# A change to a kernel

A Trainium2 kernel in Tile. Each change is traced through the code before it is run; then its result is given, and at the end why.

## The reference

~~~python
import numpy as np
import jax
import jax.numpy as jnp
def _softmax(x, axis=-1):
    return jax.nn.softmax(x, axis=axis)
def _gelu(x):
    return jax.nn.gelu(x, approximate=True)
def _silu(x):
    return jax.nn.silu(x)
def _sigmoid(x):
    return jax.nn.sigmoid(x)
def _layernorm(x, axis=-1, eps=1e-05):
    m = jnp.mean(x, axis=axis, keepdims=True)
    v = jnp.var(x, axis=axis, keepdims=True)
    return (x - m) / jnp.sqrt(v + eps)
def _scatter_add(tgt, idx, src, axis=0):
    return tgt.at[idx].add(src)
def _segment_sum(src, seg, n):
    return jax.ops.segment_sum(src, seg, n)
kernel_name = 'mk_sandwich_d1_jaxref_r4_c14b80'
def setup_inputs(seed: int=0):
    np.random.seed(seed)
    _w = jnp.asarray
    def _L0_attn_setup():
        import jax, jax.numpy as jnp
        import numpy as np
        D_MODEL = 256
        N_HEADS = 16
        HEAD_DIM = D_MODEL // N_HEADS
        MAX_LEN = 512
        BATCH = 2
        SEQ = 512
        key = jax.random.key(seed)
        ks = jax.random.split(key, 10)
        s = 1.0 / np.sqrt(D_MODEL)
        inp = {'x': jax.random.normal(ks[0], (BATCH, SEQ, D_MODEL), dtype=jnp.float32), 'Wq': jax.random.uniform(ks[1], (D_MODEL, D_MODEL), jnp.float32, -s, s), 'bq': jax.random.uniform(ks[2], (D_MODEL,), jnp.float32, -s, s), 'Wk': jax.random.uniform(ks[3], (D_MODEL, D_MODEL), jnp.float32, -s, s), 'bk': jax.random.uniform(ks[4], (D_MODEL,), jnp.float32, -s, s), 'Wv': jax.random.uniform(ks[5], (D_MODEL, D_MODEL), jnp.float32, -s, s), 'bv': jax.random.uniform(ks[6], (D_MODEL,), jnp.float32, -s, s), 'Wo': jax.random.uniform(ks[7], (D_MODEL, D_MODEL), jnp.float32, -s, s), 'bo': jax.random.uniform(ks[8], (D_MODEL,), jnp.float32, -s, s), 'rel_emb': jax.random.normal(ks[9], (MAX_LEN * 2 - 1, HEAD_DIM), dtype=jnp.float32)}
        return inp
    _L0_attn_in = _L0_attn_setup()
    def _L0_ffn_setup():
        import jax, jax.numpy as jnp
        import numpy as np
        B, S, D = (8, 1024, 256)
        E, R, K = (6, 16, 2)
        key = jax.random.key(seed)
        ks = jax.random.split(key, 9)
        sc = 0.02
        return {'x': jax.random.normal(ks[0], (B, S, D), jnp.float32), 'base_W': jax.random.normal(ks[1], (D, D), jnp.float32) * sc, 'base_b': jax.random.normal(ks[2], (D,), jnp.float32) * sc, 'shared_A': jax.random.normal(ks[3], (R, D), jnp.float32) * sc, 'shared_B': jax.random.normal(ks[4], (D, R), jnp.float32) * sc, 'routed_A': jax.random.normal(ks[5], (E, R, D), jnp.float32) * sc, 'routed_B': jax.random.normal(ks[6], (E, D, R), jnp.float32) * sc, 'router_W': jax.random.normal(ks[7], (E, D), jnp.float32) * sc, 'router_b': jax.random.normal(ks[8], (E,), jnp.float32) * sc}
    _L0_ffn_in = _L0_ffn_setup()
    _d = {'L0_attn_x': _L0_attn_in['x'], 'L0_attn_Wq': _L0_attn_in['Wq'], 'L0_attn_bq': _L0_attn_in['bq'], 'L0_attn_Wk': _L0_attn_in['Wk'], 'L0_attn_bk': _L0_attn_in['bk'], 'L0_attn_Wv': _L0_attn_in['Wv'], 'L0_attn_bv': _L0_attn_in['bv'], 'L0_attn_Wo': _L0_attn_in['Wo'], 'L0_attn_bo': _L0_attn_in['bo'], 'L0_attn_rel_emb': _L0_attn_in['rel_emb'], 'L0_ffn_base_W': _L0_ffn_in['base_W'], 'L0_ffn_base_b': _L0_ffn_in['base_b'], 'L0_ffn_shared_A': _L0_ffn_in['shared_A'], 'L0_ffn_shared_B': _L0_ffn_in['shared_B'], 'L0_ffn_routed_A': _L0_ffn_in['routed_A'], 'L0_ffn_routed_B': _L0_ffn_in['routed_B'], 'L0_ffn_router_W': _L0_ffn_in['router_W'], 'L0_ffn_router_b': _L0_ffn_in['router_b']}
    _x0 = _d['L0_attn_x']
    _d['L0_attn_x'] = jax.random.normal(jax.random.fold_in(jax.random.key(seed), 1), (16, 1024, 256), dtype=_x0.dtype)
    del _x0
    return _d
def reference(L0_attn_x, L0_attn_Wq, L0_attn_bq, L0_attn_Wk, L0_attn_bk, L0_attn_Wv, L0_attn_bv, L0_attn_Wo, L0_attn_bo, L0_attn_rel_emb, L0_ffn_base_W, L0_ffn_base_b, L0_ffn_shared_A, L0_ffn_shared_B, L0_ffn_routed_A, L0_ffn_routed_B, L0_ffn_router_W, L0_ffn_router_b):
    def _L0_attn_ref(x, Wq, bq, Wk, bk, Wv, bv, Wo, bo, rel_emb):
        import jax, jax.numpy as jnp
        import numpy as np
        D_MODEL = 256
        N_HEADS = 16
        HEAD_DIM = D_MODEL // N_HEADS
        MAX_LEN = 512
        BATCH = 2
        SEQ = 512
        B, L, _ = x.shape
        def lin(x, W, b):
            return jnp.einsum('bld,ed->ble', x, W) + b
        def split_heads(t):
            return t.reshape(B, L, N_HEADS, HEAD_DIM).transpose(0, 2, 1, 3)
        q = split_heads(lin(x, Wq, bq))
        k = split_heads(lin(x, Wk, bk))
        v = split_heads(lin(x, Wv, bv))
        r = jnp.arange(L)
        idx = r[None, :] - r[:, None] + (MAX_LEN - 1)
        rel = rel_emb[idx]
        qk = jnp.einsum('bhld,bhrd->bhlr', q, k) / np.sqrt(HEAD_DIM)
        qk = qk + jnp.einsum('bhld,lrd->bhlr', q, rel)
        att = jax.nn.softmax(qk, axis=-1)
        out = jnp.einsum('bhlr,bhrd->bhld', att, v)
        out = out.transpose(0, 2, 1, 3).reshape(B, L, D_MODEL)
        return lin(out, Wo, bo)
    def _L0_ffn_ref(x, base_W, base_b, shared_A, shared_B, routed_A, routed_B, router_W, router_b):
        import jax, jax.numpy as jnp
        import numpy as np
        B, S, D = (8, 1024, 256)
        E, R, K = (6, 16, 2)
        base_out = jax.lax.stop_gradient(jnp.einsum('bsi,oi->bso', x, base_W) + base_b)
        shared_out = jnp.einsum('bsr,or->bso', jnp.einsum('bsi,ri->bsr', x, shared_A), shared_B)
        logits = jnp.einsum('bsi,ei->bse', x, router_W) + router_b
        gate = jax.nn.softmax(logits, axis=-1)
        topk_w, topk_i = jax.lax.top_k(gate, K)
        sparse_w = jnp.sum(jax.nn.one_hot(topk_i, E, dtype=gate.dtype) * topk_w[..., None], axis=-2)
        sparse_w = sparse_w / (jnp.sum(sparse_w, axis=-1, keepdims=True) + 1e-06)
        h = jnp.einsum('bsi,eri->bser', x, routed_A)
        routed_outs = jnp.einsum('bser,eor->bseo', h, routed_B)
        routed_out = jnp.einsum('bseo,bse->bso', routed_outs, sparse_w)
        return base_out + shared_out + routed_out
    x = L0_attn_x
    x = x + _layernorm(_L0_attn_ref(_layernorm(x, axis=-1), L0_attn_Wq, L0_attn_bq, L0_attn_Wk, L0_attn_bk, L0_attn_Wv, L0_attn_bv, L0_attn_Wo, L0_attn_bo, L0_attn_rel_emb), axis=-1)
    x = x + _layernorm(_L0_ffn_ref(_layernorm(x, axis=-1), L0_ffn_base_W, L0_ffn_base_b, L0_ffn_shared_A, L0_ffn_shared_B, L0_ffn_routed_A, L0_ffn_routed_B, L0_ffn_router_W, L0_ffn_router_b), axis=-1)
    return x
_drawn_inputs = setup_inputs
def setup_inputs(seed=0):
    import zlib
    import numpy as np
    out = dict(_drawn_inputs(seed))
    spreads = {}
    factors = {}
    for name, (base, spread) in spreads.items():
        noise = np.random.default_rng([zlib.crc32(name.encode()), seed]).standard_normal(out[name].shape)
        drawn = base * np.exp(spread * noise) if base else spread * noise
        out[name] = jnp.asarray(drawn.astype(out[name].dtype))
    for name, factor in factors.items():
        out[name] = (out[name] * factor).astype(out[name].dtype)
    return out
~~~

## The kernel

This version passes the check below. Lines that stand in the diff are not repeated here, as marked.

~~~python
import math
from contextlib import ExitStack
import concourse.bass as bass
import concourse.tile as tile
from concourse import bass_isa, mybir
from concourse.masks import make_identity
from concourse._compat import with_exitstack
F32 = mybir.dt.float32
F16 = mybir.dt.float16
I32 = mybir.dt.int32
AF = mybir.ActivationFunctionType
ALU = mybir.AluOpType
AX = mybir.AxisListType
PSUM = bass.MemoryType.PSUM
DRAM = bass.MemoryType.DRAM
P = 128
L = 1024
D = 256
H = 16
HD = 16
NJ = L // P
# ... lines 22 to 32 stand in the diff
    ctx: ExitStack,
    tc: tile.TileContext,
    x: bass.AP,
    wq: bass.AP,
    wk: bass.AP,
    wqT: bass.AP,
    wkT: bass.AP,
    wvT: bass.AP,
    woT: bass.AP,
    bq: bass.AP,
    bk: bass.AP,
    bv: bass.AP,
    bo: bass.AP,
    eT: bass.AP,
    elast: bass.AP,
    wcatT: bass.AP,
    bcat: bass.AP,
    base_b: bass.AP,
    router_b: bass.AP,
    out: bass.AP,
):
    nc = tc.nc
    NB = x.shape[0]
    cst = ctx.enter_context(tc.tile_pool(name="cst", bufs=1))
    dram = ctx.enter_context(tc.tile_pool(name="dram", bufs=1, space=DRAM))
    ident = cst.tile([P, P], F32, tag="ident", name="ident")
    make_identity(nc, ident)
# ... lines 60 to 72 stand in the diff
    wvs = cst.tile([P, 2, D], F32, tag="wvs", name="wvs")
    wos = cst.tile([P, 2, D], F32, tag="wos", name="wos")
    wcs = cst.tile([P, 2, WCAT], F32, tag="wcs", name="wcs")
    bcs = cst.tile([112, D], F32, tag="bcs", name="bcs")
    bvb = cst.tile([P, D], F32, tag="bvb", name="bvb")
    bob = cst.tile([P, D], F32, tag="bob", name="bob")
# ... lines 79 to 84 stand in the diff
        nc.vector.memset(gp[i][:], -1.0)
        nc.vector.memset(m2[i][:], -2.0)
# ... lines 87 to 94 stand in the diff
        nc.sync.dma_start(wn[:, 2:4, :], wk.rearrange("(c p) d -> p c d", p=P))
        with nc.allow_non_contiguous_dma("small vectors"):
# ... lines 97 to 105 stand in the diff
        nc.sync.dma_start(wcs[:], wcatT.rearrange("(c p) e -> p c e", p=P))
        nc.sync.dma_start(bcs[:], bcat)
        nc.sync.dma_start(bob[:], bcast(bo, D))
        nc.sync.dma_start(bbb[:], bcast(base_b, D))
        nc.sync.dma_start(rbb[:], bcast(router_b, 6))
        bnd = wp.tile([P, 8], F32, tag="bnd", name="bnd")
        nc.vector.tensor_reduce(bnd[:, 0:4], wn[:], AX.X, ALU.add, apply_absolute_value=True)
# ... lines 113 to 120 stand in the diff
        nc.vector.scalar_tensor_tensor(bm[:, 1:2], bm[:, 1:2], 0.25, bnd[:, 4:5], ALU.mult, ALU.add)
        bx = wp.tile([P, 2], F32, tag="bx", name="bx")
        nc.gpsimd.partition_all_reduce(bx[:], bm[:], P, bass_isa.ReduceOp.max)
        nc.vector.tensor_scalar_max(bx[:], bx[:], 2.0 ** -100)
        bi = wp.tile([P, 2], I32, tag="bi", name="bi")
        nc.vector.tensor_single_scalar(bi[:], bx[:].bitcast(I32), 23, ALU.logical_shift_right)
        si = wp.tile([P, 4], I32, tag="si", name="si")
        nc.vector.tensor_scalar(si[:, 0:2], bi[:], -1, 127 + EXP_TOP + 126, ALU.mult, ALU.add)
        nc.vector.tensor_scalar(si[:, 2:4], bi[:], -(EXP_TOP - 1), None, ALU.add)
        nc.vector.tensor_single_scalar(si[:], si[:], 23, ALU.logical_shift_left)
        sf = si[:].bitcast(F32)
        nc.vector.tensor_copy(sc[:, 0:2], sf[:, 0:2])
# ... lines 133 to 148 stand in the diff
    wp = ctx.enter_context(tc.tile_pool(name="wp", bufs=1))
    psd = ctx.enter_context(tc.tile_pool(name="psd", bufs=2, space=PSUM))
# ... lines 151 to 163 stand in the diff
        st = wp.tile([P, 6], F32, tag=tag + "st", name=tag + "st", bufs=2)
        mv = wp.tile([P, 2], F32, tag=tag + "mv", name=tag + "mv", bufs=2)
        rs = wp.tile([P, 1], F32, tag=tag + "rs", name=tag + "rs", bufs=2)
        nc.vector.bn_stats(st[:], src[:])
        nc.vector.bn_aggr(mv[:], st[:])
        nc.gpsimd.tensor_scalar(rs[:], mv[:, 1:2], EPS, None, ALU.add)
        nc.gpsimd.tensor_tensor(rs[:], rs[:], mhalf[:, 0:1], ALU.pow)
        return mv, rs
    def ln_apply(dst, src, st):
        mv, rs = st
        nc.vector.tensor_scalar(dst, src, mv[:, 0:1], rs[:], ALU.subtract, ALU.mult)
    def transposed(src, tag):
# ... lines 176 to 182 stand in the diff
        b, j = divmod(u, NJ)
        xt = wp.tile([P, D], F32, tag="xt", name="xt", bufs=2)
        nc.sync.dma_start(xt[:], x[b, j * P:(j + 1) * P, :])
# ... lines 186 to 192 stand in the diff
        yield
        pm = psm.tile([P, 512], F32, tag="pm", name="pq")
        for i, w in enumerate((wqs, wqs, wks, wks)):
            et = i % 2
# ... lines 197 to 213 stand in the diff
        vt = wp.tile([P, H, VW], F32, tag="vt", name="vt")
# ... lines 215 to 230 stand in the diff
        VT[b, c] = t
# ... lines 232 to 273 stand in the diff
                nc.vector.tensor_copy(dstv, srcv)
# ... lines 275 to 293 stand in the diff
        nc.vector.tensor_reduce(nm[:], pm[0:64, 0:P].rearrange("p (a j) -> p j a", j=32), AX.X, ALU.max,
# ... lines 295 to 303 stand in the diff
    def attend(u, c):
        T = TT.pop((u, c))
        v = VT[u // NJ, c]
# ... lines 307 to 314 stand in the diff
        avs = wp.tile([P, 512], F32, tag="avs", name="avs")
        nc.vector.tensor_copy(avs[:], av[:])
        yield
        pm = psm.tile([P, 512], F32, tag="pm", name="pf")
        for s in range(4):
            nc.tensor.transpose(pm[:, s * P:(s + 1) * P], avs[:, s * P:(s + 1) * P], ident[:])
# ... lines 321 to 338 stand in the diff
        ln_apply(y[:], y[:], st)
        x1 = wp.tile([P, D], F32, tag="x1", name="x1", bufs=2)
        nc.gpsimd.tensor_tensor(x1[:], xo[:], y[:], ALU.add)
# ... lines 342 to 348 stand in the diff
        yield
        pc = psc.tile([P, 512], F32, tag="pc", name="pc")
        for dc in range(2):
            nc.tensor.matmul(pc[:, 0:WCAT], gT[:, dc, :], wcs[:, dc, :], start=(dc == 0), stop=False,
                             skip_group_check=True)
        g = gp[u % 2]
        sm = wp.tile([P, 32], F32, tag="sm", name="sm")
        lg, ge, nmx, ssum = sm[:, 0:6], sm[:, 8:14], sm[:, 14:15], sm[:, 15:16]
        nc.vector.tensor_tensor(lg, pc[:, D + 112:WCAT], rbb[:], ALU.add)
        nc.vector.tensor_reduce(nmx, lg, AX.X, ALU.max, negate=True)
        nc.scalar.activation(ge, lg, AF.Exp, bias=nmx, accum_out=ssum)
        yield
        nc.vector.reciprocal(ssum, ssum)
        nc.vector.tensor_scalar(g[:, 0:6], ge, ssum, None, ALU.mult)
        m8, rp, w6 = sm[:, 16:24], sm[:, 24:32], sm[:, 0:6]
        nc.vector.max(m8, g[:])
        nc.vector.tensor_copy(m2[u % 2][:, 0:2], m8[:, 0:2])
        nc.vector.match_replace(rp, m2[u % 2][:], g[:], 0.0)
        nc.vector.tensor_tensor(w6, g[:, 0:6], rp[:, 0:6], ALU.subtract)
        nc.vector.tensor_reduce(ssum, w6, AX.X, ALU.add)
        nc.vector.tensor_scalar(ssum, ssum, 1e-6, None, ALU.add)
        nc.vector.reciprocal(ssum, ssum)
        hs = wp.tile([P, 7, 16], F32, tag="hs", name="hs")
        nc.scalar.copy(hs[:, 0, :], pc[:, D:D + 16])
        nc.vector.scalar_tensor_tensor(hs[:, 1:7, :], pc[:, D + 16:D + 112].rearrange("p (e r) -> p e r", r=16),
                                       ssum, w6.unsqueeze(2).to_broadcast([P, 6, 16]), ALU.mult, ALU.mult)
        yield
        pt = psm.tile([P, 512], F32, tag="pm", name="ph")
        nc.tensor.transpose(pt[0:112, 0:P], hs[:].rearrange("p e r -> p (e r)"), ident[:])
        hsT = wp.tile([112, P], F32, tag="hsT", name="hsT")
# ... lines 379 to 444 stand in the diff
        base_b=f("base_b"), router_b=f("router_b"),
    )
    return {k: np.ascontiguousarray(v) for k, v in d.items()}
def kernel(**inputs):
    import concourse.bacc as _bacc
    from concourse.bass_utils import run_bass_kernel_spmd as _run
    nc = _bacc.Bacc("TRN2", target_bir_lowering=False, num_devices=1)
    arrays, args = {}, []
    for name, a in layout(**inputs).items():
        arrays[f"in_{name}_dram"] = a
# ... lines 455 to 461 stand in the diff
~~~

## The check

Each version is built for the chip and then run in the instruction-level simulator with its race detector on. The run must end, and the outputs must be finite and agree with the reference within bounds. A version can fail by a data race, a semaphore race, a deadlock, NaN or inf, wrong values, a read of memory that it has not written, or a refusal by the build. The simulator fills memory that was never written with NaN and refuses most reads of bytes that still belong to an earlier tile. Tile gives a tile its slot at its first write; tiles of one tag take their slots in the order in which the code first writes them, while other ready work may be reordered; a deadlock over slots is found when the kernel is built.

## Change 1, to the kernel above

~~~diff
--- before.py
+++ after.py
@@ -22,11 +22,14 @@
 NC = L // P
 VW = HD + 1
 EXP_TOP = 14
-XW = 2047
+XW = 2048
+EW = XW + 8
 WCAT = 374
-TB = 14
+TB = 13
 LAG = 12
-DVE_EVAC = (3, 7)
+QOFF = 3
+DVE_EVAC = (1, 6)
+MANUAL = True
 EPS = 1e-5
 @with_exitstack
 def tile_attn_ffn(
@@ -60,13 +63,15 @@
     sc = cst.tile([P, 8], F32, tag="sc", name="sc")
     mhalf = cst.tile([P, 8], F32, tag="mhalf", name="mhalf")
     nc.gpsimd.memset(mhalf[:], -0.5)
-    etab = cst.tile([112, XW], F16, tag="etab", name="etab")
+    tabA = cst.tile([P, EW], F16, tag="tabA", name="tabA")
+    tabB = cst.tile([P, EW], F16, tag="tabB", name="tabB")
+    mk = cst.tile([P, 2], F16, tag="mk", name="mk")
     def bcast(ap1, n):
         return bass.AP(ap1.tensor, ap1.offset, [[0, P], [1, n]])
     qs, ks, vs = [], [], []
     for b in range(NB):
         qs.append(dram.tile([2, NJ, D, P], F16, tag=f"qs{b}", name=f"qs{b}"))
-        ks.append(dram.tile([2, NC, D, P], F16, tag=f"ks{b}", name=f"ks{b}"))
+        ks.append(dram.tile([2, NC + 3, D, P], F16, tag=f"ks{b}", name=f"ks{b}"))
         vs.append(dram.tile([L, H * VW], F32, tag=f"vs{b}", name=f"vs{b}"))
     wqs = cst.tile([P, 2, D], F32, tag="wqs", name="wqs")
     wks = cst.tile([P, 2, D], F32, tag="wks", name="wks")
@@ -79,6 +84,7 @@
     bbb = cst.tile([P, D], F32, tag="bbb", name="bbb")
     rbb = cst.tile([P, 6], F32, tag="rbb", name="rbb")
     bs = cst.tile([P, 6], F32, tag="bs", name="bs")
+    es = dram.tile([2, 16, XW], F16, tag="es", name="es")
     gp = [cst.tile([P, 8], F32, tag=f"gp{i}", name=f"gp{i}") for i in range(2)]
     m2 = [cst.tile([P, 8], F32, tag=f"m2{i}", name=f"m2{i}") for i in range(2)]
     for i in range(2):
@@ -87,8 +93,8 @@
     with tc.tile_pool(name="init", bufs=1) as wp:
         wn = wp.tile([P, 4, D], F32, tag="wn", name="wn")
         bqk = wp.tile([P, 6], F32, tag="bqk", name="bqk")
-        ef = wp.tile([112, XW], F32, tag="ef", name="ef")
-        nc.gpsimd.memset(ef[:], 0.0)
+        ef = wp.tile([P, XW // 8], F32, tag="ef", name="ef")
+        nc.sync.dma_start(ef[:], eT.rearrange("d (s y) -> (d s) y", s=8))
         nc.sync.dma_start(wqs[:], wqT.rearrange("(c p) e -> p c e", p=P))
         nc.sync.dma_start(wks[:], wkT.rearrange("(c p) e -> p c e", p=P))
         nc.sync.dma_start(wn[:, 0:2, :], wq.rearrange("(c p) d -> p c d", p=P))
@@ -97,9 +103,6 @@
             nc.sync.dma_start(bqk[:, 0:2], bq.rearrange("(c p) -> p c", p=P))
             nc.sync.dma_start(bqk[:, 2:4], bk.rearrange("(c p) -> p c", p=P))
             nc.sync.dma_start(bqk[:, 4:5], elast)
-        for g in range(3):
-            nc.sync.dma_start(ef[16 * g:16 * g + 16, :], eT)
-            nc.sync.dma_start(ef[64 + 16 * g:80 + 16 * g, 1:XW], eT[:, 0:XW - 1])
         nc.sync.dma_start(wvs[:], wvT.rearrange("(c p) e -> p c e", p=P))
         nc.sync.dma_start(bvb[:], bcast(bv, D))
         nc.sync.dma_start(wos[:], woT.rearrange("(c p) e -> p c e", p=P))
@@ -113,8 +116,7 @@
         ab = wp.tile([P, 4], F32, tag="ab", name="ab")
         nc.vector.tensor_reduce(ab[:], bqk[:, 0:4].unsqueeze(2), AX.X, ALU.add, apply_absolute_value=True)
         nc.vector.scalar_tensor_tensor(bnd[:, 0:4], bnd[:, 0:4], 16.0, ab[:], ALU.mult, ALU.add)
-        nc.vector.memset(bnd[:, 4:5], 0.0)
-        nc.vector.tensor_reduce(bnd[0:16, 4:5], ef[0:16, :], AX.X, ALU.max, apply_absolute_value=True)
+        nc.vector.tensor_reduce(bnd[:, 4:5], ef[:], AX.X, ALU.max, apply_absolute_value=True)
         bm = wp.tile([P, 2], F32, tag="bm", name="bm")
         nc.vector.tensor_tensor(bm[:, 0:1], bnd[:, 0:1], bnd[:, 1:2], ALU.max)
         nc.vector.tensor_tensor(bm[:, 1:2], bnd[:, 2:3], bnd[:, 3:4], ALU.max)
@@ -133,16 +135,28 @@
         nc.vector.tensor_tensor(sc[:, 2:3], sf[:, 2:3], sf[:, 3:4], ALU.mult)
         nc.vector.tensor_single_scalar(sc[:, 3:4], sc[:, 1:2], 0.25, ALU.mult)
         sq, sk, ds, sk4 = sc[:, 0:1], sc[:, 1:2], sc[:, 2:3], sc[:, 3:4]
+        nc.vector.tensor_scalar(ef[:], ef[:], sk, None, ALU.mult)
+        eh = wp.tile([P, 2, XW // 8], F16, tag="eh", name="eh")
+        nc.vector.tensor_copy(eh[:, 0, :], ef[:])
+        nc.vector.tensor_tensor(eh[:, 1, :], ef[:], eh[:, 0, :], ALU.subtract)
+        nc.sync.dma_start(es[:].rearrange("t d (s y) -> (d s) t y", s=8), eh[:])
+        nc.vector.memset(tabA[:, 0:8], 0.0)
+        nc.vector.memset(tabB[:, 0:8], 0.0)
+        for tab, rows in ((tabA, ((0, 1), (1, 1), (0, 1), (0, 2), (1, 2), (0, 2), (0, 0), (1, 0))),
+                          (tabB, ((0, 3), (1, 3), (0, 3), (0, 7), (1, 7), (0, 7), (0, 0), (0, 4)))):
+            for g, (hl, sh) in enumerate(rows):
+                nc.sync.dma_start(tab[16 * g:16 * g + 16, sh:sh + XW], es[hl])
+        nc.vector.tensor_scalar(wks[:], wks[:], sk4, None, ALU.mult)
         nc.vector.tensor_scalar(wqs[:], wqs[:], sq, None, ALU.mult)
-        nc.vector.tensor_scalar(wks[:], wks[:], sk4, None, ALU.mult)
         nc.vector.tensor_scalar(bs[:, 0:2], bqk[:, 0:2], sq, None, ALU.mult)
         nc.vector.tensor_scalar(bs[:, 2:4], bqk[:, 2:4], sk4, None, ALU.mult)
-        nc.vector.tensor_scalar(ef[:], ef[:], sk[:112], None, ALU.mult)
-        nc.scalar.copy(etab[:], ef[:])
-        elo = wp.tile([112, XW], F16, tag="elo", name="elo")
-        nc.vector.tensor_tensor(elo[:], ef[:], etab[:], ALU.subtract)
-        nc.sync.dma_start(etab[16:32, :], elo[16:32, :])
-        nc.sync.dma_start(etab[80:96, :], elo[80:96, :])
+        for i in (4, 5):
+            nc.vector.scalar_tensor_tensor(bs[:, i:i + 1], bqk[:, 4:5], sk, bs[:, i - 2:i - 1], ALU.mult, ALU.add)
+        mf = wp.tile([P, 4], F32, tag="mf", name="mf")
+        for i, (lo_, hi_) in enumerate(((0, 48), (96, 112), (48, 96), (112, 128))):
+            nc.vector.tensor_reduce(mf[:, i:i + 1], ident[:, lo_:hi_], AX.X, ALU.add)
+        for i in range(2):
+            nc.vector.tensor_tensor(mk[:, i:i + 1], mf[:, 2 * i:2 * i + 1], mf[:, 2 * i + 1:2 * i + 2], ALU.add)
     tp = ctx.enter_context(tc.tile_pool(name="tp", bufs=TB))
     kp = ctx.enter_context(tc.tile_pool(name="kp", bufs=8))
     qp = ctx.enter_context(tc.tile_pool(name="qp", bufs=1))
@@ -151,13 +165,15 @@
     psa = ctx.enter_context(tc.tile_pool(name="psa", bufs=1, space=PSUM))
     psm = ctx.enter_context(tc.tile_pool(name="psm", bufs=2, space=PSUM))
     psc = ctx.enter_context(tc.tile_pool(name="psc", bufs=1, space=PSUM))
-    qc = [qp.tile([112, 2, 8, P], F16, tag=f"qc{i}", name=f"qc{i}") for i in range(2)]
-    qz = [qp.tile([112, 64, 2, H], F16, tag=f"qz{i}", name=f"qz{i}") for i in range(2)]
+    qc = [qp.tile([96, 2, 8, P], F16, tag=f"qc{i}", name=f"qc{i}") for i in range(2)]
+    qa = [qp.tile([P, 32, 3, H], F16, tag=f"qa{i}", name=f"qa{i}") for i in range(2)]
+    qb = [qp.tile([P, 16, 4, H], F16, tag=f"qb{i}", name=f"qb{i}") for i in range(2)]
     av = psa.tile([P, 512], F32, tag="av", name="av")
     nc.vector.memset(av[:], 0.0)
     for i in range(2):
         nc.gpsimd.memset(qc[i][:], 0.0)
-        nc.gpsimd.memset(qz[i][:], 0.0)
+        nc.gpsimd.memset(qa[i][:], 0.0)
+        nc.gpsimd.memset(qb[i][:], 0.0)
     nms = dram.tile([NB * NJ, 2048], F32, tag="nms", name="nms")
     NU = NB * NJ
     def ln_stats(src, tag):
@@ -176,7 +192,7 @@
         pt = psm.tile([P, 512], F32, tag="pm", name="pt")
         for dc in range(2):
             nc.tensor.transpose(pt[:, dc * P:(dc + 1) * P], src[:, dc * P:(dc + 1) * P], ident[:])
-        dst = wp.tile([P, 2, P], F32, tag=tag, name=tag)
+        dst = wp.tile([P, 2, P], F32, tag="w", name=tag, bufs=6)
         nc.scalar.copy(dst[:].rearrange("p c k -> p (c k)"), pt[:, 0:2 * P])
         return dst
     def qkv(u):
@@ -186,7 +202,7 @@
         yield
         st = ln_stats(xt, "a")
         yield
-        ht = wp.tile([P, D], F32, tag="ht", name="ht")
+        ht = wp.tile([P, D], F32, tag="w", name="ht", bufs=6)
         ln_apply(ht[:], xt[:], st)
         yield
         hT = transposed(ht, "hT")
@@ -197,17 +213,21 @@
             for dc in range(2):
                 nc.tensor.matmul(pm[:, i * P:(i + 1) * P], w[:, dc, et * P:(et + 1) * P], hT[:, dc, :],
                                  start=(dc == 0), stop=(dc == 1))
-        hi = wp.tile([P, 4, P], F16, tag="hi", name="hi")
-        lo = wp.tile([P, 4, P], F16, tag="lo", name="lo")
-        for i in range(4):
-            cols = slice(i * P, (i + 1) * P)
+        n = 6 if j >= 5 else 4
+        hi = wp.tile([P, 6, P], F16, tag="hi", name="hi")
+        lo = wp.tile([P, 6, P], F16, tag="lo", name="lo")
+        for i in range(n):
+            cols = slice((i - i // 4 * 2) * P, (i - i // 4 * 2 + 1) * P)
             nc.scalar.activation(hi[:, i, :], pm[:, cols], AF.Identity, bias=bs[:, i:i + 1])
             nc.vector.scalar_tensor_tensor(lo[:, i, :], pm[:, cols], bs[:, i:i + 1], hi[:, i, :],
                                            ALU.add, ALU.subtract)
+        yield
         for hl, tl in ((0, hi), (1, lo)):
-            for i, dst in ((0, qs[b]), (2, ks[b])):
-                nc.sync.dma_start(dst[hl, j].rearrange("(c p) l -> p c l", p=P), tl[:, i:i + 2, :])
-        yield
+            for i, dst in ((0, qs[b][hl, j]), (2, ks[b][hl, j]), (4, ks[b][hl, j + 3] if j >= 5 else None)):
+                if dst is not None:
+                    dv = dst.rearrange("(d c h) l -> c h d l", d=HD, c=2)
+                    for cc in range(2):
+                        nc.sync.dma_start(dv[cc], tl[:, i + cc, :])
         pm = psm.tile([P, 512], F32, tag="pm", name="pv")
         for dc in range(2):
             nc.tensor.matmul(pm[:, 0:D], hT[:, dc, :], wvs[:, dc, :], start=(dc == 0), stop=(dc == 1))
@@ -215,16 +235,16 @@
         nc.gpsimd.memset(vt[:, :, HD:VW], 1.0)
         nc.vector.tensor_tensor(vt[:, :, 0:HD], pm[:, 0:D].rearrange("p (h d) -> p h d", d=HD),
                                 bvb[:].rearrange("p (h d) -> p h d", d=HD), ALU.add)
+        yield
         nc.sync.dma_start(vs[b][j * P:(j + 1) * P, :], vt[:].rearrange("p h w -> p (h w)"))
     KT, VT, TT, AC, MQ = {}, {}, {}, {}, {}
-    def load_k(b, c):
-        t = kp.tile([112, 8, P], F16, tag="k", name="k")
-        nc.gpsimd.memset(t[32:64, :, :], 0.0)
-        src = ks[b][:, c, :, :].rearrange("s (hp par d) r -> s par d hp r", par=2, d=HD)
+    def load_k(b, c, far=False):
+        t = kp.tile([96, 8, P], F16, tag="kf" if far else "k", name="k", bufs=2 if far else 8)
+        src = ks[b][:, c + 3 * far].rearrange("s (d par h) r -> s par d h r", par=2, d=HD)
         for par in range(2):
             for g, hl in ((0, 0), (1, 1), (2, 0)):
-                nc.sync.dma_start(t[64 * par + 16 * g:64 * par + 16 * g + 16, :, :], src[hl, par])
-        KT[b, c] = t
+                nc.sync.dma_start(t[48 * par + 16 * g:48 * par + 16 * g + 16, :, :], src[hl, par])
+        KT[b, c, far] = t
     def load_v(b, c):
         t = kp.tile([P, H * VW], F32, tag="v", name="v")
         nc.sync.dma_start(t[:], vs[b][c * P:(c + 1) * P, :])
@@ -232,42 +252,61 @@
     def load_q(u):
         b, j = divmod(u, NJ)
         i = u % 2
-        src = qs[b][:, j, :, :].rearrange("s (h d) l -> s d h l", d=HD)
-        srp = qs[b][:, j, :, :].rearrange("s (hp par d) l -> s par d hp l", par=2, d=HD)
+        src = qs[b][:, j].rearrange("s (d par h) l -> s par d h l", par=2, d=HD)
+        q1 = qp.tile([P, H, P], F16, tag="q1", name="q1")
+        for g, hl in enumerate((0, 0, 1, 0, 0, 1, 0, 0)):
+            nc.sync.dma_start(q1[16 * g:16 * g + 16, :, :], src[hl].rearrange("par d h l -> d par h l"))
         for par in range(2):
             for g, hl in ((0, 0), (1, 0), (2, 1)):
-                rows = slice(64 * par + 16 * g, 64 * par + 16 * g + 16)
-                nc.sync.dma_start(qc[i][rows, par, :, :], srp[hl, par])
-        q1 = qp.tile([112, H, P], F16, tag="q1", name="q1")
-        for par in range(2):
-            for g, hl in ((0, 0), (1, 0), (2, 1)):
-                rows = slice(64 * par + 16 * g, 64 * par + 16 * g + 16)
-                nc.sync.dma_start(q1[rows, :, :], src[hl])
-        for par in range(2):
-            rows = slice(64 * par, 64 * par + 48)
-            nc.gpsimd.tensor_copy(
-                qz[i][rows, :, par, :],
-                q1[rows].rearrange("p h (i two) -> p two i h", two=2)[:, par])
+                rows = slice(48 * par + 16 * g, 48 * par + 16 * g + 16)
+                nc.sync.dma_start(qc[i][rows, par, :, :], src[hl, par])
+        yield
+        m96 = mk[0:96].unsqueeze(1).unsqueeze(3)
+        for r in range(2):
+            nc.gpsimd.tensor_tensor(
+                qa[i][0:96, :, 1 + r, :], q1[0:96].rearrange("p h (x t) -> p t x h", t=4)[:, 1 + r],
+                mk[0:96, r:r + 1].unsqueeze(2).to_broadcast([96, 32, H]), ALU.mult)
+            yield
+        for r in range(2):
+            nc.gpsimd.tensor_tensor(
+                qb[i][0:96, :, 2 + r, :], q1[0:96].rearrange("p h (x t) -> p t x h", t=8)[:, 3 + 4 * r],
+                mk[0:96, r:r + 1].unsqueeze(2).to_broadcast([96, 16, H]), ALU.mult)
+        nc.gpsimd.tensor_copy(qa[i][96:P, :, 0, :], q1[96:P].rearrange("p h (x t) -> p t x h", t=4)[:, 0])
+        yield
+        for g in (6, 7):
+            nc.sync.dma_start(q1[16 * g:16 * g + 16, :, :], src[1].rearrange("par d h l -> d par h l"))
+        yield
+        for r in range(2):
+            nc.gpsimd.tensor_tensor(
+                qb[i][96:P, :, r, :], q1[96:P].rearrange("p h (x t) -> p t x h", t=8)[:, 4 * r],
+                mk[96:P, r:r + 1].unsqueeze(2).to_broadcast([32, 16, H]), ALU.mult)
     def fill(u, c):
         b, j = divmod(u, NJ)
         i = u % 2
         T = tp.tile([P, H, P], F32, tag="T", name="T")
-        k = KT[b, c]
+        far = c - j >= 5
+        k = KT[b, c, far]
         for hb in range(2):
             ps = psd.tile([P, 2, 512], F32, tag="ps", name="ps")
             for qq in range(2):
                 l32 = 2 * hb + qq
                 bank = ps[:, qq, :]
-                for ii in range(16):
-                    ip = 16 * l32 + ii
-                    x0 = P * c - P * j - 2 * ip + 1023
-                    nc.tensor.matmul(bank[:, ii * 32:(ii + 1) * 32], etab[:, x0:x0 + P],
-                                     qz[i][:, ip].rearrange("p a h -> p (a h)"),
-                                     start=(ii == 0), stop=False, skip_group_check=True)
-                bv_ = bank.rearrange("p (l hp a) -> p hp a l", l=32, a=2)
+                bl = bank.rearrange("p (l h) -> p l h", h=H)
+                for g in range(0 if far else 4):
+                    G = 4 * l32 + g
+                    x0 = P * c - P * j - 8 * G + 1023
+                    for a in range(2):
+                        nc.tensor.matmul(bl[:, 8 * g + 4 * a:8 * g + 4 * a + 3], tabA[:, x0 - 4 * a:x0 - 4 * a + P],
+                                         qa[i][:, 2 * G + a], start=(g == 0 and a == 0), stop=False,
+                                         skip_group_check=True)
+                    o = bl[:, 8 * g:8 * g + 8]
+                    o = bass.AP(o.tensor, o.offset, [o.ap[0], [3 * H, 2], [4 * H, 2], [1, H]])
+                    nc.tensor.matmul(o, tabB[:, x0:x0 + P], qb[i][:, G], start=False, stop=False,
+                                     skip_group_check=True)
+                bv_ = bank.rearrange("p (l a hp) -> p hp a l", l=32, a=2)
                 for hp in range(8):
                     nc.tensor.matmul(bv_[:, hp], k[:, hp, :], qc[i][:, :, hp, 32 * l32:32 * l32 + 32],
-                                     start=False, stop=(hp == 7), skip_group_check=True)
+                                     start=(far and hp == 0), stop=(hp == 7), skip_group_check=True)
             dstv = T[:, :, 64 * hb:64 * hb + 64].rearrange("p h l -> p l h")
             srcv = ps[:].rearrange("p q (l h) -> p (q l) h", h=H)
             if hb == 1 and c in DVE_EVAC:
@@ -275,19 +314,23 @@
             else:
                 nc.scalar.copy(dstv, srcv)
         TT[u, c] = T
-        tf = T[:].rearrange("p h l -> p (h l)")
+    def rowmax(u, c):
+        tf = TT[u, c][:].rearrange("p h l -> p (h l)")
         if c == 1:
             AC[u] = wp.tile([P, 2048], F32, tag="acc", name="acc")
             nc.vector.tensor_tensor(AC[u][:], TT[u, 0][:].rearrange("p h l -> p (h l)"), tf, ALU.max)
-        elif c > 1:
+        elif 1 < c < NC - 1:
             nc.vector.tensor_tensor(AC[u][:], AC[u][:], tf, ALU.max)
-        if c == NC - 1:
-            mq = wp.tile([P, 64], F32, tag="mq", name="mq")
-            nc.vector.tensor_reduce(mq[:], AC.pop(u)[:].rearrange("p (b k) -> p b k", k=32), AX.X, ALU.max,
-                                    apply_transpose=True)
-            MQ[u] = mq
+    def redmax(u, last):
+        mq = wp.tile([P, 64], F32, tag=f"mq{last}", name="mq")
+        src = TT[u, NC - 1][:].rearrange("p h l -> p (h l)") if last else AC.pop(u)[:]
+        nc.vector.tensor_reduce(mq[:], src.rearrange("p (b k) -> p b k", k=32), AX.X, ALU.max,
+                                apply_transpose=True)
+        MQ[u, last] = mq
+        if last:
+            nc.vector.tensor_tensor(mq[:], mq[:], MQ.pop((u, 0))[:], ALU.max)
     def chain(u):
-        mq = MQ.pop(u)
+        mq = MQ.pop((u, 1))
         pm = psm.tile([P, 512], F32, tag="pm", name="pm")
         nc.tensor.transpose(pm[0:64, 0:P], mq[:], ident[:])
         nm = wp.tile([64, 32], F32, tag="nm", name="nm")
@@ -295,9 +338,10 @@
                                 negate=True)
         row = nms[u, :]
         nc.sync.dma_start(row.rearrange("(b j) -> b j", j=32), nm[:])
+    def shift(u, c):
+        row = nms[u, :]
         src = bass.AP(row.tensor, row.offset, [[0, P], [1, 2048]])
-        for c in range(NC):
-            nc.gpsimd.dma_start(TT[u, c][:].rearrange("p h l -> p (h l)"), src, accum_op=ALU.add)
+        nc.gpsimd.dma_start(TT[u, c][:].rearrange("p h l -> p (h l)"), src, accum_op=ALU.add)
     def expo(u, c):
         tf = TT[u, c][:].rearrange("p h l -> p (h l)")
         nc.scalar.activation(tf, tf, AF.Exp, scale=ds)
@@ -307,8 +351,9 @@
         for s in range(4):
             for jj in range(4):
                 h = 4 * s + jj
+                hh = 8 * (h % 2) + h // 2
                 nc.tensor.matmul(av[32 * jj:32 * jj + VW, s * P:(s + 1) * P], v[:, h * VW:(h + 1) * VW],
-                                 T[:, h, :], start=(c == 0 and s == 0), stop=(c == NC - 1 and s == 3),
+                                 T[:, hh, :], start=(c == 0 and s == 0), stop=(c == NC - 1 and s == 3),
                                  skip_group_check=True)
     def post(u):
         b, j = divmod(u, NJ)
@@ -321,18 +366,18 @@
         pv = pm[:].rearrange("p (h w) -> p h w", w=32)
         rc = wp.tile([P, H], F32, tag="rc", name="rc")
         nc.vector.reciprocal(rc[:], pv[:, :, HD])
-        ot = wp.tile([P, D], F32, tag="ot", name="ot")
+        ot = wp.tile([P, D], F32, tag="w", name="ot", bufs=6)
         nc.vector.tensor_tensor(ot[:].rearrange("p (h d) -> p h d", d=HD), pv[:, :, 0:HD],
                                 rc[:].unsqueeze(2).to_broadcast([P, H, HD]), ALU.mult)
         yield
         oT = transposed(ot, "oT")
-        xo = wp.tile([P, D], F32, tag="xo", name="xo")
+        xo = wp.tile([P, D], F32, tag="w", name="xo", bufs=6)
         nc.sync.dma_start(xo[:], x[b, j * P:(j + 1) * P, :])
         yield
         pm = psm.tile([P, 512], F32, tag="pm", name="po")
         for dc in range(2):
             nc.tensor.matmul(pm[:, 0:D], oT[:, dc, :], wos[:, dc, :], start=(dc == 0), stop=(dc == 1))
-        y = wp.tile([P, D], F32, tag="y", name="y")
+        y = wp.tile([P, D], F32, tag="w", name="y", bufs=6)
         nc.vector.tensor_tensor(y[:], pm[:, 0:D], bob[:], ALU.add)
         st = ln_stats(y, "b")
         yield
@@ -342,7 +387,7 @@
         yield
         st = ln_stats(x1, "c")
         yield
-        h2 = wp.tile([P, D], F32, tag="h2", name="h2")
+        h2 = wp.tile([P, D], F32, tag="w", name="h2", bufs=6)
         ln_apply(h2[:], x1[:], st)
         yield
         gT = transposed(h2, "gT")
@@ -379,66 +424,93 @@
         nc.scalar.copy(hsT[:], pt[0:112, 0:P])
         yield
         nc.tensor.matmul(pc[:, 0:D], hsT[:], bcs[:], start=False, stop=True, skip_group_check=True)
-        y2 = wp.tile([P, D], F32, tag="y2", name="y2")
+        y2 = wp.tile([P, D], F32, tag="w", name="y2", bufs=6)
         nc.vector.tensor_tensor(y2[:], pc[:, 0:D], bbb[:], ALU.add)
         st = ln_stats(y2, "d")
         yield
         ln_apply(y2[:], y2[:], st)
         nc.gpsimd.tensor_tensor(y2[:], x1[:], y2[:], ALU.add)
+        yield
         nc.sync.dma_start(out[b, j * P:(j + 1) * P, :], y2[:])
-    first = [qkv(u) for u in range(NJ)]
-    for t in range(NJ + 6):
-        for u in range(NJ):
-            if u <= t:
-                next(first[u], None)
-    for c in range(NC):
-        load_k(0, c)
-    load_q(0)
+    NS = NU * NC
     live = []
-    NS = NU * NC
-    for s in range(NS + LAG + 2 * NC + 12):
-        if s < NS:
-            u, c = divmod(s, NC)
-            b, j = divmod(u, NJ)
-            fill(u, c)
-            if j == NJ - 1 and b + 1 < NB:
-                load_k(b + 1, c)
-            if c == 3 and u + 1 < NU:
-                load_q(u + 1)
-            if c == 0 and u + NJ < NU:
-                live.append(qkv(u + NJ))
-        if s >= NC and s % NC == 0 and s // NC <= NU:
-            chain(s // NC - 1)
-        if s >= LAG - 4:
-            u2, c2 = divmod(s - LAG + 4, NC)
-            if u2 < NU and u2 % NJ == 0:
-                load_v(u2 // NJ, c2)
+    def advance():
         for g in list(live):
-            try:
+            if next(g, live) is live:
+                live.remove(g)
+    def drive(g):
+        live.append(g)
+    with tc.manual_schedule() if MANUAL else ExitStack():
+        for t in range(NJ + 1):
+            if t < NJ:
+                drive(qkv(t))
+            advance()
+            if t == 6:
+                for _ in load_q(0):
+                    pass
+            if t >= 6:
+                load_k(0, t - 6)
+        for s in range(NS + LAG + 2 * NC + 12):
+            if LAG <= s < NS + LAG:
+                expo(*divmod(s - LAG, NC))
+            if s >= LAG + NC and (s - LAG) % NC == 0 and (s - LAG) // NC <= NU:
+                g = post((s - LAG) // NC - 1)
                 next(g)
-            except StopIteration:
-                live.remove(g)
-        if LAG < s <= NS + LAG:
-            u3, c3 = divmod(s - LAG - 1, NC)
-            attend(u3, c3)
-            if c3 == NC - 1:
-                g = post(u3)
-                next(g)
-                live.append(g)
-        if LAG <= s < NS + LAG:
-            expo(*divmod(s - LAG, NC))
+                drive(g)
+            if 1 <= s <= NS:
+                u, c = divmod(s - 1, NC)
+                rowmax(u, c)
+                if c == NC - 2:
+                    pass
+                if c == NC - 1:
+                    redmax(u, 1)
+            if s < NS:
+                u, c = divmod(s, NC)
+                fill(u, c)
+                if c == NC - 1:
+                    redmax(u, 0)
+            if s >= NC and s % NC == 0 and s // NC <= NU:
+                chain(s // NC - 1)
+            advance()
+            if LAG <= s < NS + LAG:
+                attend(*divmod(s - LAG, NC))
+            if s < NS:
+                b, j = divmod(u, NJ)
+                if c == 1 and u + 1 < NU:
+                    drive(load_q(u + 1))
+                if c == QOFF and u + NJ < NU:
+                    drive(qkv(u + NJ))
+                if b == 0 and j == 0 and c + 3 < NC:
+                    load_k(0, c + 3)
+                s1 = s + 4
+                u1, c1 = divmod(s1, NC)
+                if u1 < NU and c1 - u1 % NJ >= 5:
+                    load_k(u1 // NJ, c1, True)
+                if s >= 1:
+                    u1, c1 = divmod(s - 1, NC)
+                    if u1 % NJ == NJ - 1 and u1 + 1 < NU:
+                        load_k(u1 // NJ + 1, c1)
+            elif s == NS:
+                pass
+            if s >= LAG - 4:
+                u2, c2 = divmod(s - LAG + 4, NC)
+                if u2 < NU and u2 % NJ == 0:
+                    load_v(u2 // NJ, c2)
+            if NC + 1 <= s < NS + NC + 1:
+                shift(*divmod(s - NC - 1, NC))
 def layout(**i):
     import numpy as np
     a = {k: np.asarray(v) for k, v in i.items()}
     g = lambda n: a["L0_attn_" + n]
     f = lambda n: a["L0_ffn_" + n]
     r = g("rel_emb")
-    ext = np.concatenate([r[511:1023], r, np.repeat(r[1022:1023], 512, axis=0)], axis=0)
+    ext = np.concatenate([r[511:1023], r, np.repeat(r[1022:1023], 513, axis=0)], axis=0)
+    pe = np.arange(256).reshape(8, 2, 16).transpose(1, 0, 2).reshape(256)
     ra = f("routed_A").reshape(96, 256)
     rb = f("routed_B").transpose(0, 2, 1).reshape(96, 256)
     d = dict(
-        x=g("x"), wq=g("Wq"), wk=g("Wk"), wqT=g("Wq").T, wkT=g("Wk").T, wvT=g("Wv").T, woT=g("Wo").T,
-        bq=g("bq"), bk=g("bk"), bv=g("bv"), bo=g("bo"),
+        x=g("x"), wq=g("Wq")[pe], wk=g("Wk")[pe], wqT=g("Wq").T[:, pe], wkT=g("Wk").T[:, pe], wvT=g("Wv").T, woT=g("Wo").T,
+        bq=g("bq")[pe], bk=g("bk")[pe], bv=g("bv"), bo=g("bo"),
         eT=ext.T, elast=np.tile(r[1022], 8).reshape(128, 1),
         wcatT=np.concatenate([f("base_W"), f("shared_A"), ra, f("router_W")], axis=0).T,
         bcat=np.concatenate([f("shared_B").T, rb], axis=0),
@@ -455,7 +527,7 @@
         args.append(nc.dram_tensor(f"in_{name}_dram", a.shape, mybir.dt.from_np(a.dtype), kind="ExternalInput").ap())
     shape = arrays["in_x_dram"].shape
     args.append(nc.dram_tensor("out_0_dram", shape, F32, kind="ExternalOutput").ap())
-    with tile.TileContext(nc) as tc:
+    with tile.TileContext(nc, schedule_with_timeline_sim=True) as tc:
         tile_attn_ffn(tc, *args)
     r = _run(nc, [arrays], core_ids=[0])
     return r.results[0]["out_0_dram"]
~~~

### Trace

1. Hunks in order.
- Constants: `XW` 2048, `EW` 2056, `TB` 13, `QOFF` 3, `MANUAL`.
- `tabA`, `tabB`, `mk` replace `etab`; `ks` gains three slots (8..10); DRAM tile `es` is new.
- `ef` becomes [128, 256]; `eh` is split into `es`; the tables are loaded by row shifts; `bs` columns 4 and 5 and the masks are formed.
- `qc` and `k` shrink to 96 rows; `qa` and `qb` replace `qz`; tag "w" (6 slots) takes several work tiles.
- `qkv`: six hi/lo columns, the `yield` moved in front of the q/k stores, another before the `vs` store.
- `load_k` gets `far`; `load_q` becomes a generator; `fill` is rewritten; `rowmax`, `redmax`, `shift` are split out.
- `attend` uses `hh`; the main loop is rewritten under `manual_schedule`; `layout` permutes heads by `pe`.

2. Tables: can a read touch an unwritten column? A table row holds `es` from column `sh` to `sh + 2048`, and columns 0..7 are zeroed first. The lowest `x0` is at c=0, j=7, G=15: -896-120+1023 = 7, and `x0 - 4a` reaches 3. `tabA` shifts are at most 2, so the lowest `es` index is 1; `tabB` with shift 7 gives index 0. The highest non-far block is c-j=4, G=0: 1535..1662. All are written columns. `eT` has 512+1023+513 = 2048 columns, which `(s y)` with s=8 divides into 256.

3. Far blocks: is a constant row right? With c-j>=5 the smallest r-l is 640-127 = 513, so the index is at least 1024, past 1022, and clamps to row 1022. `bs[:, 4:6]` adds `elast*sk` to the k bias, and `(i - i // 4 * 2)` maps i=4,5 to pm blocks 2 and 3, the k projections. The partition is hp*16+d under `pe`, and `elast` repeats with period 16, so d matches.

4. `fill`: does each query get all three hi/lo terms? `tabA` rows 0..47 have shift 1 with q slot 1, rows 48..95 shift 2 with slot 2, rows 96..127 shift 0 with slot 0 (two terms, q hi). `tabB` gives shifts 3 and 7 in full, and rows 96..127 give the lo-q term at shifts 0 and 4. The output pattern [3H,2],[4H,2] visits queries 0,4,3,7, the order of the `qb` slots. The masks from `ident` are 1 on 0..47 and 96..111, then on 48..95 and 112..127. The sums agree.

5. PSUM: the Trainium skill's PSUM page says a starting matmul clears bits over the bank and its quadrants, and later matmuls overwrite where a bit is clear and add where it is set. Only g=0, a=0 starts (or hp=0 in a far block). Slots 3 and 7 are overwritten by `tabB`, slots 0 and 4 are added to, and all eight queries are covered before the k matmuls add. A far block has disjoint columns for each hp. Closed by `start=(g == 0 and a == 0)`.

6. Legality: the new GpSimd multiplies use SBUF only, start at partition 0 or 96, and have matching three-dimensional shapes. The stores `dv[cc]` [8,16,128] against `tl[:, i + cc, :]` [128,128], and the q1 load [16,2,8,128] against [16,16,128], have equal counts in equal order but different ranks; the Trainium skill does not say whether the builder minds. This remains a small doubt.

7. `load_q` timing: it is driven at c=1 after that trip's `advance()`, so its six parts run at c=2..7. `fill(u+1, 0)` comes on the next trip. `q1` rows 96..127 are overwritten only after the `qa` copy in program order, and Tile orders that. Complete in time.

8. `qkv` segments, counted by yield: (1) load x, (2) stats, (3) `ht`, (4) `transposed`, (5) q/k projection and hi/lo, (6) the q/k stores and V, (7) the `vs` store. The moved `yield` puts the stores into segment 6; they were in segment 5 before.

9. First batch: `drive(qkv(t))` precedes `advance()`, so segment 6 of `qkv(t)` runs at trip t+5. `load_q(0)` and `load_k(0, 0)` at t=6 follow trip 5. `load_k(0, 3)` at s=0 follows qkv(3)'s stores at t=8. qkv(7) stores at trip 12, which is s=3, and `load_k(0, 7)` is at s=4. The far load of c=5 at s=1 follows the advance of s=1, where qkv(5) runs segment 6. All hold.

10. Later batches: does `load_k(1, c)` follow its stores? In the main loop `advance()` comes before `if c == QOFF and u + NJ < NU: drive(qkv(u + NJ))`, so the first segment runs at the next trip. For u=7, c=3, s = 59, and qkv(15) is driven. Its segments 1..6 run at s=60,61,62,63,64,65. Thus `ks[1][hl, 7]` is first stored at s=65.

11. The reader: `u1, c1 = divmod(s - 1, NC)` with `u1 % NJ == NJ - 1`. At s=64, divmod(63, 8) = (7, 7), so `load_k(1, 7)` is issued at s=64. At s=64 qkv(15) has only projected; its stores come a trip later. A middle case: `load_k(1, 6)` at s=63 reads what qkv(14), driven at s=51, stored at s=57, and is safe. Only c=7 is too early.

12. Can something reorder this? Tile's dependencies follow the traced order, so a later write becomes a write after the read, and it cannot feed it. `ks[1]` has one tile per batch (`tag=f"ks{b}"`), its slot 7 is written by no other line (far stores go to 8..10), and nothing initialises it. `KT[1, 7, False]` therefore takes never-written DRAM. Block c=7 is used by `fill(u, 7)` for j=3..7 of batch 1 (j=0..2 take the far tile). The same occurs at every batch boundary.

13. Remaining places: far loads for u=8, c=7 come at s=67 and read slot 10, stored at s=65: fine. `load_v(1, 7)` is at s=79, after the `vs` store at s=66: fine. `T` tiles: `attend` of s-12 frees a slot each trip, so at most 13 are live against `TB` 13: the order fill(s), attend(s-12), fill(s+1) fits.

14. Weighing: the early `load_k(b + 1, 7)` is certain on every schedule, at fifteen boundaries. It reads DRAM bytes never written, which the simulator fills with NaN; the read itself is met first, and NaN in batch 1 would be its consequence. The rank mismatch of step 6 is only possible. The forecast is failure by a read of unwritten memory.

Verdict before the run: it reads memory that it has not written, or goes out of bounds (chance of passing: 7 in 100).

### Result

The version produced NaN or inf.

~~~text
NonfiniteError: ks1_75 has 16384 nan elements, 100%
~~~

## Trying a fix

Steps 10 to 12 found it: `ks1_75` is `ks[1]`, and 16384 elements are one [16, 8, 128] load in `load_k(1, 7)`, issued at s=64 before qkv(15) stores at s=65. The repair must issue that load after s=65's `advance()`; lagging the reader leaves producer timing intact.

~~~diff
--- before.py
+++ after.py
@@ -487,6 +487,6 @@
                 if u1 < NU and c1 - u1 % NJ >= 5:
                     load_k(u1 // NJ, c1, True)
-                if s >= 1:
-                    u1, c1 = divmod(s - 1, NC)
+                if s >= 2:
+                    u1, c1 = divmod(s - 2, NC)
                     if u1 % NJ == NJ - 1 and u1 + 1 < NU:
                         load_k(u1 // NJ + 1, c1)
~~~

`load_k(1, c)` now comes at s=58+c, so c=7 falls at s=65 after `advance()` has issued the stores. `fill(8, 0)` at s=64 still follows its load at s=58, and `fill(11, 7)` at s=95 is the first near use of block 7. The guard keeps s=1 from giving batch index -1. The eight `k` slots are freed by `fill(7, c)` at s=56+c. A numerical fault in later batches, hidden until now, is the remaining risk. Chance of passing: 88 in 100.

The patched version passed the check.

The run confirms that the patch cures the order; it was not run on a chip. It gives up one trip of lead for every block loaded across a batch boundary. "must issue that load after s=65's `advance()`" is too strong: by the code's order `QOFF = 2`, not run, would store at s=64 before the load. "batch index -1" is false: `u1` would be -1, and `u1 // NJ + 1` gives 0, hence a premature `load_k(0, 7)`.

## Why change 1 failed

The rule comes from the code's order and the check: the bytes that a load reads from a DRAM tile must be stored, in traced order, before that load.

In the earlier passing kernel `qkv(u + NJ)` was appended at c==0 and advanced in the same trip, with its q/k stores in segment five. For the last block of batch 1 that was s=60, before the load at s=63.

A chip would be harmed too (not run): by the code's order, K block 7 would hold whatever the DRAM held, at each of the fifteen batch boundaries.

The trace in hindsight. The cause forecast was right, and the passing run of the patched version bears it out.

Step 11 decided it by comparing the trip of the load with the trip of the store. Steps 8, 10, 11 and 12 hold when recounted.

The class forecast in step 14 and in the verdict, a read of unwritten memory, differs from the class reported, NaN or inf.

The result settles step 6's doubt: the build accepted the DMAs with different ranks, since the version reached the simulator.

To carry over. When a change moves a `yield` in a staged generator, the trip at which the generator is driven, or the trip of a load, recount the trip of its store against the trip of every load of that buffer, including the last block at a batch boundary.
